# A change to a kernel

A Trainium2 kernel in Tile for eight cores. Each change is traced through the code before it is run; then its result is given, and at the end why.

## The inputs

From the reference program:

~~~python
kernel_name = 'mk_prb_d1_jaxref_r8_a50ee6'
~~~

The reference program's inputs, by name, type and shape, before any split over the cores:

~~~text
L0_attn_x: bfloat16 [4, 512, 128]
L0_attn_ln1_g: bfloat16 [128]
L0_attn_ln1_b: bfloat16 [128]
L0_attn_ln2_g: bfloat16 [128]
L0_attn_ln2_b: bfloat16 [128]
L0_attn_W_qkv: bfloat16 [128, 384]
L0_attn_W_O: bfloat16 [128, 128]
L0_attn_b_O: bfloat16 [128]
L0_attn_W_ug: bfloat16 [128, 256]
L0_attn_b_ug: bfloat16 [256]
L0_attn_B_w: bfloat16 [128, 128]
L0_attn_A: bfloat16 [128]
L0_attn_C_w: bfloat16 [128, 128]
L0_attn_mlp_W1: bfloat16 [128, 512]
L0_attn_mlp_b1: bfloat16 [512]
L0_attn_mlp_W2: bfloat16 [512, 128]
L0_attn_mlp_b2: bfloat16 [128]
L0_ffn_router_ln_w: bfloat16 [128]
L0_ffn_router_ln_b: bfloat16 [128]
L0_ffn_router_w: bfloat16 [128, 8]
L0_ffn_router_b: bfloat16 [8]
L0_ffn_exp_ln_w: bfloat16 [8, 128]
L0_ffn_exp_ln_b: bfloat16 [8, 128]
L0_ffn_w1: bfloat16 [8, 128, 512]
L0_ffn_b1: bfloat16 [8, 512]
L0_ffn_w2: bfloat16 [8, 512, 128]
L0_ffn_b2: bfloat16 [8, 128]
L0_ffn_out_ln_w: bfloat16 [128]
L0_ffn_out_ln_b: bfloat16 [128]
~~~

## The kernel

This version passes the check below. Lines that stand in the diff are not repeated here, as marked.

~~~python
import numpy as np
import ml_dtypes
import concourse.bass as bass
from concourse import mybir
A = mybir.ActivationFunctionType
ALU = mybir.AluOpType
AX = mybir.AxisListType
# ... lines 8 to 13 stand in the diff
    return {"L0_attn_x": (("core_a", "core_b"), None, None)}
def _tables():
    c = np.arange(128)
    ident = np.eye(128, dtype=np.float32)
    qsel = (c[:, None] % 32 == c[None, :] % 32).astype(np.float32)
# ... lines 19 to 26 stand in the diff
    m = np.where(band, 0.0, NEG).astype(np.float32)
    m0 = np.where(band & (kk >= 32), 0.0, NEG).astype(np.float32)
    dyn = np.zeros((2, 128, 514), np.float32)
    for h in range(2):
# ... lines 31 to 195 stand in the diff
            PE.matmul(Sg[g][:], qsel[gs, :], dyn[gs, 0:512], start=True, stop=False, tile_position=(32 * g, 0))
        for b in range(8):
# ... lines 198 to 368 stand in the diff
            DVE.bn_stats(st3[:, t, :], acc[:, t, :])
            DVE.bn_aggr(mv3[:, t, :], st3[:, t, :])
# ... lines 371 to 384 stand in the diff
        DVE.tensor_tensor(fin[:], f[:], s3[:], op=ALU.add)
        every = T([128, 8, 256], BF, "every")
        with tc.collective(replica_groups=[list(range(8))], shared_outs=[every[:]], sems=1) as cc:
# ... lines 388 to 394 stand in the diff
~~~

## The check

Each version is built for the chip and then run in the instruction-level simulator with its race detector on. The run must end, and the outputs must be finite and agree with the reference within bounds. A version can fail by a data race, a semaphore race, a deadlock, NaN or inf, wrong values, a read of memory that it has not written, or a refusal by the build. The simulator fills memory that was never written with NaN and refuses most reads of bytes that still belong to an earlier tile. Tile gives a tile its slot at its first write; tiles of one tag take their slots in the order in which the code first writes them, while other ready work may be reordered; a deadlock over slots is found when the kernel is built.

## Change 1, to the kernel above

~~~diff
--- before.py
+++ after.py
@@ -8,6 +8,7 @@
 BF = mybir.dt.bfloat16
 F32 = mybir.dt.float32
 U32 = mybir.dt.uint32
+ET = mybir.EngineType
 EPS = 1e-5
 NEG = -1.0e30
 def input_shard_spec():
@@ -19,8 +20,8 @@
     hmask = ((c[:, None] // 8) % 4 == np.arange(4)[None, :]).astype(np.float32)
     iota = np.tile(np.arange(8, dtype=np.float32)[None, :], (128, 1))
     j = np.arange(512)
-    sel = (c[:, None] % 32 == 2 * (j[None, :] // 128) + (j[None, :] % 128) // 64).astype(np.float32)
-    cst = np.concatenate([ident, qsel, hmask, iota, sel], axis=1)
+    sel = -(c[:, None] % 32 == 2 * (j[None, :] // 128) + (j[None, :] % 128) // 64).astype(np.float32)
+    cst = np.concatenate([qsel, hmask, iota, sel], axis=1)
     q = c[:, None] % 32
     kk = np.arange(64)[None, :]
     band = (kk > q) & (kk <= q + 32)
@@ -31,165 +32,160 @@
         for b in range(8):
             dyn[h, :, b * 64:(b + 1) * 64] = m0 if (h == 0 and b == 0) else m
         dyn[h, :, 512] = float(h)
-    return cst.astype(ml_dtypes.bfloat16), dyn.astype(ml_dtypes.bfloat16)
+    bf = ml_dtypes.bfloat16
+    return ident.astype(bf), cst.astype(bf), dyn.astype(bf)
 def kernel(tc, ins, outs):
     nc = tc.nc
     I = {k.replace("L0_", ""): v for k, v in ins.items()}
     out = outs[0]
-    cst_np, dyn_np = _tables()
+    id_np, cst_np, dyn_np = _tables()
+    id_d = nc.inline_tensor(id_np, name="id_tab")
     cst_d = nc.inline_tensor(cst_np, name="cst_tab")
     dyn_d = nc.inline_tensor(dyn_np, name="dyn_tab")
-    PE, ACT, DVE, POOL = nc.tensor, nc.scalar, nc.vector, nc.gpsimd
-    with tc.sbuf_pool(name="sb", bufs=1) as sb, tc.psum_pool(name="ps", bufs=1) as ps:
+    PE, ACT, DVE, POOL, SP = nc.tensor, nc.scalar, nc.vector, nc.gpsimd, nc.sync
+    with tc.sbuf_pool(name="sb", bufs=1) as sb, tc.psum_pool(name="ps", bufs=1) as ps, \
+            tc.manual_schedule(engines={ET.PE, ET.Activation, ET.DVE, ET.Pool, ET.SP}):
         def T(shape, dt, name):
             return sb.tile(shape, dt, name=name)
-        pid = nc.sync.partition_id()
+        def bank(tag, bufs, shape=(128, 512), dt=F32, name=None):
+            return ps.tile(list(shape), dt, tag=tag, bufs=bufs, name=name or tag)
+        def vrow(k):
+            return I[k].rearrange("(a d) -> a d", a=1)
+        pid = SP.partition_id()
         half = pid % 2
-        ACT.preload_act_table_set("natural_log_exp_and_others")
+        x0 = I["attn_x"][0]
         x_t = T([128, 4, 128], BF, "x_t")
-        x0 = I["attn_x"][0]
-        nc.sync.dma_start(out=x_t[:, 2:4, :], in_=x0[bass.ds(half * 256, 256), :].rearrange("(a p) d -> p a d", p=128))
-        nc.sync.dma_start(out=x_t[:, 0:2, :], in_=x0[0:256, :].rearrange("(a p) d -> p a d", p=128))
-        cst = T([128, 780], BF, "cst")
-        nc.scalar.dma_start(out=cst[:], in_=cst_d[:, :])
-        ident = cst[:, 0:128]
-        qsel = cst[:, 128:256]
-        sel = cst[:, 268:780]
-        rows = T([128, 128], BF, "rows")
-        POOL.memset(rows[:], 0.0)
-        R = {}
-        r = 0
-        def addrow(name, ap, n, eng, width=128):
-            nonlocal r
-            R[name] = r
-            eng.dma_start(out=rows[r:r + n, 0:width], in_=ap)
-            r += n
-        v1 = lambda k: I[k].rearrange("(a d) -> a d", a=1)
-        addrow("ln1_g", v1("attn_ln1_g"), 1, nc.scalar)
-        addrow("ln1_b", v1("attn_ln1_b"), 1, nc.scalar)
+        ident = T([128, 128], BF, "ident")
+        rows1 = T([2, 128], BF, "rows1")
+        cst = T([128, 652], BF, "cst")
+        ACT.dma_start(out=x_t[:, 0:2, :], in_=x0[0:256, :].rearrange("(p a) d -> p a d", a=2))
+        ACT.dma_start(out=ident[:], in_=id_d[:, :])
+        ACT.dma_start(out=rows1[0:1, :], in_=vrow("attn_ln1_g"))
+        ACT.dma_start(out=rows1[1:2, :], in_=vrow("attn_ln1_b"))
+        SP.dma_start(out=x_t[:, 2:4, :], in_=x0[bass.ds(half * 256, 256), :].rearrange("(p a) d -> p a d", a=2))
         wqkv = T([128, 384], BF, "wqkv")
-        nc.sync.dma_start(out=wqkv[:], in_=I["attn_W_qkv"][:, :])
+        SP.dma_start(out=wqkv[:], in_=I["attn_W_qkv"][:, :])
+        SP.dma_start(out=cst[:], in_=cst_d[:, :])
+        dyn = T([128, 514], BF, "dyn")
+        SP.dma_start(out=dyn[:], in_=dyn_d[bass.ds(half, 1), :, :].rearrange("a p f -> p (a f)"))
         wug = T([128, 256], BF, "wug")
-        nc.sync.dma_start(out=wug[:], in_=I["attn_W_ug"][:, :])
+        SP.dma_start(out=wug[:], in_=I["attn_W_ug"][:, :])
         bw = T([128, 128], BF, "bw")
-        nc.scalar.dma_start(out=bw[:], in_=I["attn_B_w"][:, :])
-        addrow("A", v1("attn_A"), 1, nc.gpsimd)
-        addrow("b_ug", I["attn_b_ug"].rearrange("(a d) -> a d", d=128), 2, nc.gpsimd)
-        addrow("rlw", v1("ffn_router_ln_w"), 1, nc.gpsimd)
-        addrow("rlb", v1("ffn_router_ln_b"), 1, nc.gpsimd)
-        addrow("ew", I["ffn_exp_ln_w"][:, :], 8, nc.gpsimd)
-        addrow("eb", I["ffn_exp_ln_b"][:, :], 8, nc.gpsimd)
-        addrow("b1", I["ffn_b1"].rearrange("e (c i) -> (e c) i", i=128), 32, nc.gpsimd)
-        addrow("rb", v1("ffn_router_b"), 1, nc.gpsimd, width=8)
-        dyn = T([128, 514], BF, "dyn")
-        nc.sync.dma_start(out=dyn[:], in_=dyn_d[bass.ds(half, 1), :, :].rearrange("a p f -> p (a f)"))
-        rw_b = T([128, 8], BF, "rw_b")
-        nc.scalar.dma_start(out=rw_b[:], in_=I["ffn_router_w"][:, :])
+        SP.dma_start(out=bw[:], in_=I["attn_B_w"][:, :])
         w1 = T([128, 8, 512], BF, "w1")
         w2 = T([128, 8, 4, 128], BF, "w2")
         w1v = I["ffn_w1"].rearrange("e h i -> h e i")
-        w2v = I["ffn_w2"].rearrange("e (c i) h -> i e c h", i=128)
-        nc.sync.dma_start(out=w1[:, 0:2, :], in_=w1v[:, 0:2, :])
-        nc.sync.dma_start(out=w2[:, 0:2], in_=w2v[:, 0:2])
+        w2v = I["ffn_w2"].rearrange("e (p c) h -> p e c h", c=4)
+        SP.dma_start(out=w1[:, 0:2, :], in_=w1v[:, 0:2, :])
+        rw_b = T([128, 8], BF, "rw_b")
+        SP.dma_start(out=rw_b[:], in_=I["ffn_router_w"][:, :])
+        SP.dma_start(out=w2[:, 0:2], in_=w2v[:, 0:2])
         wo = T([128, 128], BF, "wo")
-        nc.sync.dma_start(out=wo[:], in_=I["attn_W_O"][:, :])
+        SP.dma_start(out=wo[:], in_=I["attn_W_O"][:, :])
         cw = T([128, 128], BF, "cw")
-        nc.sync.dma_start(out=cw[:], in_=I["attn_C_w"][:, :])
-        addrow("ln2_g", v1("attn_ln2_g"), 1, nc.gpsimd)
-        addrow("ln2_b", v1("attn_ln2_b"), 1, nc.gpsimd)
-        addrow("b_O", v1("attn_b_O"), 1, nc.gpsimd)
-        addrow("mb2", v1("attn_mlp_b2"), 1, nc.gpsimd)
-        addrow("mb1", I["attn_mlp_b1"].rearrange("(c i) -> c i", i=128), 4, nc.gpsimd)
-        b2t = T([8, 128], BF, "b2t")
-        nc.gpsimd.dma_start(out=b2t[:], in_=I["ffn_b2"][:, :])
+        SP.dma_start(out=cw[:], in_=I["attn_C_w"][:, :])
         for e in range(2, 8, 2):
-            nc.sync.dma_start(out=w1[:, e:e + 2, :], in_=w1v[:, e:e + 2, :])
-            nc.sync.dma_start(out=w2[:, e:e + 2], in_=w2v[:, e:e + 2])
-        mw1 = T([128, 512], BF, "mw1")
-        nc.sync.dma_start(out=mw1[:], in_=I["attn_mlp_W1"][:, :])
-        mw2 = T([128, 4, 128], BF, "mw2")
-        nc.sync.dma_start(out=mw2[:], in_=I["attn_mlp_W2"].rearrange("(c i) h -> i c h", i=128))
+            SP.dma_start(out=w1[:, e:e + 2, :], in_=w1v[:, e:e + 2, :])
+            SP.dma_start(out=w2[:, e:e + 2], in_=w2v[:, e:e + 2])
+            if e == 2:
+                mw1 = T([128, 512], BF, "mw1")
+                SP.dma_start(out=mw1[:], in_=I["attn_mlp_W1"][:, :])
+                mw2 = T([128, 4, 128], BF, "mw2")
+                SP.dma_start(out=mw2[:], in_=I["attn_mlp_W2"].rearrange("(p c) h -> p c h", c=4))
         owb = T([128, 2, 128], BF, "owb")
-        nc.sync.dma_start(out=owb[:, 0, :], in_=v1("ffn_out_ln_w").to_broadcast([128, 128]))
-        nc.sync.dma_start(out=owb[:, 1, :], in_=v1("ffn_out_ln_b").to_broadcast([128, 128]))
-        NR = r
-        def bank(tag, bufs, shape=(128, 512), dt=F32, name=None):
-            return ps.tile(list(shape), dt, tag=tag, bufs=bufs, name=name or tag)
-        cf = T([128, 12], F32, "cf")
-        DVE.tensor_copy(cf[:], cst[:, 256:268])
-        hmask, iota = cf[:, 0:4], cf[:, 4:12]
+        SP.dma_start(out=owb[:, 0, :], in_=vrow("ffn_out_ln_w").to_broadcast([128, 128]))
+        SP.dma_start(out=owb[:, 1, :], in_=vrow("ffn_out_ln_b").to_broadcast([128, 128]))
+        rowsB = T([22, 128], BF, "rowsB")
+        rowsC = T([5, 128], BF, "rowsC")
+        RB = dict(rlw=0, rlb=1, A=2, b_ug=3, ew=5, eb=13)
+        RC = dict(ln2_g=0, ln2_b=1, b_O=2, mb2=3, rb=4)
+        POOL.dma_start(out=rowsB[0:1, :], in_=vrow("ffn_router_ln_w"))
+        POOL.dma_start(out=rowsB[1:2, :], in_=vrow("ffn_router_ln_b"))
+        POOL.dma_start(out=rowsB[5:13, :], in_=I["ffn_exp_ln_w"][:, :])
+        POOL.dma_start(out=rowsB[13:21, :], in_=I["ffn_exp_ln_b"][:, :])
+        POOL.dma_start(out=rowsB[2:3, :], in_=vrow("attn_A"))
+        POOL.dma_start(out=rowsB[3:5, :], in_=I["attn_b_ug"].rearrange("(a d) -> a d", d=128))
+        b1r = T([8, 512], BF, "b1r")
         epst = T([128, 4], F32, "epst")
         DVE.memset(epst[:, 0:1], EPS)
         DVE.memset(epst[:, 1:2], EPS * EPS)
         DVE.memset(epst[:, 2:4], -0.5)
+        DVE.memset(rowsC[:], 0.0)
+        ones = T([1, 256], BF, "ones")
+        DVE.memset(ones[:], 1.0)
+        mx = T([128, 4, 32], BF, "mx")
+        DVE.memset(mx[:], 0.0)
+        va = T([128, 4, 16, 9], BF, "va")
+        POOL.memset(va[:], 1.0)
         st = T([128, 4, 6], F32, "st")
         mv = T([128, 4, 2], F32, "mv")
         rA = T([128, 4], F32, "rA")
         r1 = T([128, 2], F32, "r1")
-        for h in (1, 0):
+        xhf = T([128, 2, 128], F32, "xhf")
+        xhb = T([128, 2, 128], BF, "xhb")
+        def stats(h):
             for t in (2 * h, 2 * h + 1):
                 DVE.bn_stats(st[:, t, :], x_t[:, t, :])
                 DVE.bn_aggr(mv[:, t, :], st[:, t, :])
             lnv = T([128, 2], F32, f"lnv{h}")
             ACT.activation(lnv[:], mv[:, 2 * h:2 * h + 2, 1], A.Ln, scale=1.0 + EPS, bias=epst[:, 1:2])
             ACT.activation(rA[:, 2 * h:2 * h + 2], lnv[:], A.Exp, scale=-0.5)
+        stats(0)
+        identf = T([128, 128], F32, "identf")
+        POOL.tensor_copy(identf[:], ident[:])
+        for t in (1, 0):
+            DVE.tensor_scalar(xhb[:, t, :], x_t[:, t, :], mv[:, t, 0:1], rA[:, t:t + 1], op0=ALU.subtract, op1=ALU.mult)
+        stats(1)
         lnv1 = T([128, 2], F32, "lnv1")
         ACT.activation(lnv1[:], mv[:, 2:4, 1], A.Ln, scale=1.0, bias=epst[:, 0:1])
         ACT.activation(r1[:], lnv1[:], A.Exp, scale=-0.5)
-        colp = bank("m", 2, (128, 128), BF, "colp")
-        PE.transpose(colp[:], rows[:], ident)
-        cols = T([128, 128], F32, "cols")
-        DVE.tensor_copy(cols[:], colp[:])
-        def col(name, j=0):
-            return cols[:, R[name] + j:R[name] + j + 1]
-        xhf = T([128, 2, 128], F32, "xhf")
-        xhb = T([128, 2, 128], BF, "xhb")
-        identf = T([128, 128], F32, "identf")
-        POOL.tensor_copy(identf[:], ident)
+        colp = bank("m", 2, (128, 2), BF, "colp")
+        PE.transpose(colp[:], rows1[:], ident[0:2, 0:2])
+        xTp = bank("a", 4, (128, 2, 128), BF, "xTp")
+        for t in (1, 0):
+            PE.transpose(xTp[:, t, :], xhb[:, t, :], ident[:])
+        xTo = bank("a", 4, (128, 2, 128), F32, "xTo")
         for t in range(2):
             DVE.tensor_scalar(xhf[:, t, :], x_t[:, 2 + t, :], mv[:, 2 + t, 0:1], rA[:, 2 + t:3 + t], op0=ALU.subtract, op1=ALU.mult)
-        for t in range(2):
-            DVE.tensor_scalar(xhb[:, t, :], x_t[:, t, :], mv[:, t, 0:1], rA[:, t:t + 1], op0=ALU.subtract, op1=ALU.mult)
-        xn = T([128, 2, 128], BF, "xn")
-        for t in range(2):
-            POOL.tensor_scalar(xn[:, t, :], x_t[:, 2 + t, :], mv[:, 2 + t, 0:1], r1[:, t:t + 1], op0=ALU.subtract, op1=ALU.mult)
-        xTo = bank("m", 2, (128, 256), F32, "xTo")
-        for t in range(2):
-            PE.transpose(xTo[:, t * 128:(t + 1) * 128], xhf[:, t, :], identf[:])
-        xTp = bank("m", 2, (128, 256), BF, "xTp")
-        for t in range(2):
-            PE.transpose(xTp[:, t * 128:(t + 1) * 128], xhb[:, t, :], ident)
+            PE.transpose(xTo[:, t, :], xhf[:, t, :], identf[:])
+        cols1 = T([128, 2], F32, "cols1")
+        DVE.tensor_copy(cols1[:], colp[:])
         xa = T([128, 512], BF, "xa")
-        DVE.tensor_scalar(xa[:, 256:512], xTo[:], col("ln1_g"), col("ln1_b"), op0=ALU.mult, op1=ALU.add)
-        DVE.tensor_scalar(xa[:, 0:256], xTp[:], col("ln1_g"), col("ln1_b"), op0=ALU.mult, op1=ALU.add)
-        xr = T([128, 256], F32, "xr")
-        DVE.tensor_scalar(xr[:], xTo[:], col("rlw"), col("rlb"), op0=ALU.mult, op1=ALU.add)
+        nat = lambda ap: ap.rearrange("p (q a) -> p a q", a=2)
+        DVE.tensor_scalar(nat(xa[:, 0:256]), xTp[:], cols1[:, 0:1], cols1[:, 1:2], op0=ALU.mult, op1=ALU.add)
+        DVE.tensor_scalar(nat(xa[:, 256:512]), xTo[:], cols1[:, 0:1], cols1[:, 1:2], op0=ALU.mult, op1=ALU.add)
         xhT = T([128, 256], BF, "xhT")
-        ACT.copy(xhT[:], xTo[:])
+        ACT.copy(xhT[:], xTo[:].rearrange("p a q -> p (a q)"))
         qp = bank("a", 4, (128, 256), F32, "qp")
         PE.matmul(qp[:], wqkv[:, 0:128], xa[:, 256:512], start=True, stop=True)
         kp = bank("a", 4, (128, 288), F32, "kp")
         PE.matmul(kp[:], wqkv[:, 128:256], xa[:, 224:512], start=True, stop=True)
-        vp = bank("a", 4, (128, 4, 128), F32, "vp")
+        colBp = bank("m", 2, (128, 22), BF, "colBp")
+        PE.transpose(colBp[:], rowsB[0:22, :], ident[0:22, 0:22])
+        cf = T([128, 12], F32, "cf")
+        POOL.tensor_copy(cf[:], cst[:, 128:140])
+        hmask, iota = cf[:, 0:4], cf[:, 4:12]
+        qsel = cst[:, 0:128]
+        sel = cst[:, 140:652]
+        qe = T([128, 8, 4, 32], BF, "qe")
+        qv = qp[:].rearrange("p (b q) -> p b q", q=32)
+        kT = T([128, 288], BF, "kT")
+        for h4 in (0, 1):
+            ACT.mul(qe[:, :, h4, :], qv, hmask[:, h4:h4 + 1])
+        for h4 in (2, 3):
+            DVE.tensor_scalar(qe[:, :, h4, :], qv, hmask[:, h4:h4 + 1], None, op0=ALU.mult)
+        DVE.tensor_copy(kT[:], kp[:])
+        vp = bank("m", 2, (128, 4, 128), F32, "vp")
         for b in range(8):
             c0 = (b % 2) * 64
             PE.matmul(vp[c0:c0 + 64, b // 2, :], xa[:, 224 + 32 * b:288 + 32 * b], wqkv[:, 256:384], start=True, stop=True, tile_position=(0, c0))
-        qe = T([128, 8, 4, 32], BF, "qe")
-        for h4 in range(4):
-            o = qe[:, :, h4, :]
-            i = qp[:].rearrange("p (b q) -> p b q", q=32)
-            if h4 % 2 == 0:
-                ACT.mul(o, i, hmask[:, h4:h4 + 1])
-            else:
-                DVE.tensor_scalar(o, i, hmask[:, h4:h4 + 1], None, op0=ALU.mult)
-        kT = T([128, 288], BF, "kT")
-        DVE.tensor_copy(kT[:], kp[:])
-        va = T([128, 4, 16, 9], BF, "va")
-        POOL.memset(va[:], 1.0)
-        for p in range(4):
-            ACT.copy(va[:, p, :, 0:8], vp[:, p, :].rearrange("p (h d) -> p h d", d=8))
-        mx = T([128, 4, 32], BF, "mx")
-        POOL.memset(mx[:], 0.0)
+        cols = T([128, 22], F32, "cols")
+        DVE.tensor_copy(cols[:], colBp[:])
+        def col(name, j=0):
+            return cols[:, RB[name] + j:RB[name] + j + 1]
+        xr = T([128, 256], F32, "xr")
+        DVE.tensor_scalar(xr[:], xTo[:].rearrange("p a q -> p (a q)"), col("rlw"), col("rlb"), op0=ALU.mult, op1=ALU.add)
+        ACT.copy(va[:, :, :, 0:8], vp[:].rearrange("p b (h d) -> p b h d", d=8))
         Sg = [bank("a", 4, (128, 512), F32, f"S{g}") for g in range(4)]
         for g in range(4):
             gs = slice(32 * g, 32 * g + 32)
@@ -198,171 +194,210 @@
             for g in range(4):
                 gs = slice(32 * g, 32 * g + 32)
                 PE.matmul(Sg[g][:, b * 64:(b + 1) * 64], qe[gs, b, :, :].rearrange("p h q -> p (h q)"), kT[gs, b * 32:b * 32 + 64], start=False, stop=(b == 7), tile_position=(32 * g, 0))
-        for g in range(4):
-            DVE.tensor_reduce(mx[:, g, 0:8], Sg[g][:].rearrange("p (b k) -> p b k", k=64), axis=AX.X, op=ALU.max)
-        mxp = bank("m", 2, (128, 128), BF, "mxp")
-        PE.transpose(mxp[:], mx[:].rearrange("p g c -> p (g c)"), ident)
-        nmx = T([128, 128], BF, "nmx")
-        DVE.tensor_scalar(nmx[:], mxp[:], -1.0, None, op0=ALU.mult)
+        POOL.dma_start(out=b1r[:], in_=I["ffn_b1"][:, :])
+        wdr = T([128, 128], BF, "wdr")
+        POOL.tensor_tensor(wdr[:], bw[:], wug[:, 0:128], op=ALU.add)
+        rwf = T([128, 8], F32, "rwf")
+        POOL.tensor_copy(rwf[:], rw_b[:])
+        flag = T([128, 1], F32, "flag")
+        POOL.tensor_copy(flag[:], dyn[:, 512:513])
+        POOL.dma_start(out=rowsC[4:5, 0:8], in_=vrow("ffn_router_b"))
+        xes, hes = {}, {}
+        def prep(e):
+            xe = sb.tile([128, 256], BF, tag="xe", bufs=3, name=f"xe{e}")
+            POOL.tensor_scalar(xe[:], xhT[:], col("ew", e), col("eb", e), op0=ALU.mult, op1=ALU.add)
+            hes[e] = sb.tile([128, 4, 256], BF, tag="he", bufs=8, name=f"he{e}")
+            xes[e] = xe
+        def up(e, j):
+            hp = bank("h", 2, (128, 2, 256), F32, "hp")
+            for c in range(2):
+                cc = 2 * j + c
+                PE.matmul(hp[:, c, :], b1r[0:8, cc::4], ident[0:8, e:e + 1].to_broadcast([8, 256]), start=True, stop=False)
+                PE.matmul(hp[:, c, :], w1[:, e, cc::4], xes[e][:], start=False, stop=True)
+            ACT.activation(hes[e][:, 2 * j:2 * j + 2, :], hp[:], A.Gelu)
+        prep(0)
+        prep(1)
+        ib = lambda n, r: ident[0:n, r:r + 1].to_broadcast([n, 128])
+        dp = bank("m", 2, (128, 512), F32, "dp")
+        PE.matmul(dp[:], rowsB[0:22, :], ident[0:22, RB["b_ug"]:RB["b_ug"] + 1].to_broadcast([22, 512]), start=True, stop=False) if False else None
+        PE.matmul(dp[:], wdr[:], xa[:], start=True, stop=False)
+        bug = T([22, 128], BF, "bug")
+        PE.matmul(dp[:], rowsB[0:22, :], ident[0:22, RB["b_ug"]:RB["b_ug"] + 1].to_broadcast([22, 512]), start=False, stop=True)
+        lp = bank("m", 2, (128, 2, 8), F32, "lp")
+        for t in range(2):
+            PE.matmul(lp[:, t, :], xr[:, t * 128:(t + 1) * 128], rwf[:], start=True, stop=False)
+            PE.matmul(lp[:, t, :], ib(5, RC["rb"]), rowsC[:, 0:8], start=False, stop=True)
+        up(0, 0)
+        up(0, 1)
         pT = T([128, 4, 4, 128], BF, "pT")
-        Tg = [bank("a", 4, (128, 4, 128), F32, f"ST{g}") for g in range(4)]
+        mxT = T([128, 128], BF, "mxT")
+        mxp = bank("h", 2, (128, 128), F32, "mxp")
+        Tg = []
         for g in range(4):
             gs = slice(32 * g, 32 * g + 32)
+            DVE.tensor_reduce(mx[:, g, 0:8], Sg[g][:].rearrange("p (b k) -> p b k", k=64), axis=AX.X, op=ALU.max)
+            PE.matmul(mxp[gs, :], mx[:, g, :], ident[:], start=True, stop=True, tile_position=(0, 32 * g))
+            Tg.append(bank("a", 4, (128, 4, 128), F32, f"ST{g}"))
             for p in range(4):
                 PE.matmul(Tg[g][:, p, :], dyn[gs, p * 128:(p + 1) * 128], qsel[gs, :], start=(p == 0), stop=False, tile_position=(32 * g, 0))
-        for b in range(8):
-            for g in range(4):
-                gs = slice(32 * g, 32 * g + 32)
+            for b in range(8):
                 c0 = (b % 2) * 64
                 PE.matmul(Tg[g][c0:c0 + 64, b // 2, :], kT[gs, b * 32:b * 32 + 64], qe[gs, b, :, :].rearrange("p h q -> p (h q)"), start=False, stop=False, tile_position=(32 * g, c0))
-        for p in range(4):
-            for g in range(4):
-                gs = slice(32 * g, 32 * g + 32)
-                PE.matmul(Tg[g][:, p, :], sel[gs, p * 128:(p + 1) * 128], nmx[gs, :], start=False, stop=(p == 3), tile_position=(32 * g, 0))
+            DVE.tensor_copy(mxT[gs, :], mxp[gs, :])
+            for p in range(4):
+                PE.matmul(Tg[g][:, p, :], sel[gs, p * 128:(p + 1) * 128], mxT[gs, :], start=False, stop=(p == 3), tile_position=(32 * g, 0))
+            ACT.activation(pT[:, g, :, :], Tg[g][:], A.Exp, scale=float(8 ** -0.5))
+        sT0 = T([128, 256], F32, "sT0")
+        s0 = T([128, 1], F32, "s0")
+        sT = T([128, 256], BF, "sT")
+        DVE.tensor_tensor_scan(sT0[:], col("A").to_broadcast([128, 256]), dp[:, 0:256], 0.0, op0=ALU.mult, op1=ALU.add)
+        DVE.tensor_scalar(s0[:], sT0[:, 255:256], flag[:], None, op0=ALU.mult)
+        DVE.tensor_tensor_scan(sT[:], col("A").to_broadcast([128, 256]), dp[:, 256:512], s0[:], op0=ALU.mult, op1=ALU.add)
+        ov = bank("a", 4, (128, 2, 16, 9), F32, "ov")
         for g in range(4):
-            ACT.activation(pT[:, g, :, :], Tg[g][:], A.Exp, scale=float(8 ** -0.5))
-        ov = bank("a", 4, (128, 2, 16, 9), F32, "ov")
-        for b in range(8):
-            rs = slice((b % 2) * 64, (b % 2) * 64 + 64)
-            cp = (b % 4) * 32
-            for h in range(16):
-                g, h4 = h // 4, h % 4
-                PE.matmul(ov[cp:cp + 32, b // 4, h, :], pT[rs, g, b // 2, h4 * 32:h4 * 32 + 32], va[rs, b // 2, h, :], start=True, stop=True, tile_position=((b % 2) * 64, cp))
+            for h4 in range(4):
+                for b in range(8):
+                    rs = slice((b % 2) * 64, (b % 2) * 64 + 64)
+                    cp = (b % 4) * 32
+                    h = 4 * g + h4
+                    PE.matmul(ov[cp:cp + 32, b // 4, h, :], pT[rs, g, b // 2, h4 * 32:h4 * 32 + 32], va[rs, b // 2, h, :], start=True, stop=True, tile_position=((b % 2) * 64, cp))
+        lg = T([128, 2, 8], F32, "lg")
+        DVE.tensor_copy(lg[:], lp[:])
+        m8 = T([128, 2, 8], F32, "m8")
+        i8 = T([128, 2, 8], U32, "i8")
+        for t in range(2):
+            DVE.max(m8[:, t, :], lg[:, t, :])
+            DVE.max_index(i8[:, t, :], m8[:, t, :], lg[:, t, :])
+        gp = bank("m", 2, (128, 2, 128), F32, "gp")
+        for t in range(2):
+            PE.matmul(gp[:, t, :], xa[:, 256 + t:512:2], wug[:, 128:256], start=True, stop=False)
+            PE.matmul(gp[:, t, :], ib(22, RB["b_ug"] + 1), rowsB[0:22, :], start=False, stop=True)
+        dm = T([128, 2], F32, "dm")
+        POOL.tensor_tensor(dm[:], m8[:, :, 0], m8[:, :, 1], op=ALU.subtract)
+        idf = T([128, 2, 2], F32, "idf")
+        POOL.tensor_copy(idf[:], i8[:, :, 0:2])
+        tg = T([128, 2], F32, "tg")
+        ACT.activation(tg[:], dm[:], A.Tanh, scale=0.5)
+        th = T([128, 2, 128], F32, "th")
+        ACT.activation(th[:], gp[:], A.Tanh, scale=0.5)
         rec = T([128, 2, 16], F32, "rec")
         DVE.reciprocal(rec[:], ov[:, :, :, 8])
         ob = T([128, 2, 128], BF, "ob")
+        oTp = bank("m", 2, (128, 256), BF, "oTp")
         for t in range(2):
             DVE.tensor_tensor(ob[:, t, :].rearrange("p (h d) -> p h d", d=8), ov[:, t, :, 0:8], rec[:, t, :].unsqueeze(2).to_broadcast([128, 16, 8]), op=ALU.mult)
-        oTp = bank("m", 2, (128, 256), BF, "oTp")
-        for t in range(2):
-            PE.transpose(oTp[:, t * 128:(t + 1) * 128], ob[:, t, :], ident)
+            PE.transpose(oTp[:, t * 128:(t + 1) * 128], ob[:, t, :], ident[:])
         oT = T([128, 256], BF, "oT")
         DVE.tensor_copy(oT[:], oTp[:])
-        wdr = T([128, 128], BF, "wdr")
-        POOL.tensor_tensor(wdr[:], bw[:], wug[:, 0:128], op=ALU.add)
-        dp = bank("m", 2, (128, 512), F32, "dp")
-        PE.matmul(dp[:], wdr[:], xa[:], start=True, stop=True)
-        dr = T([128, 512], F32, "dr")
-        flag = T([128, 1], F32, "flag")
-        POOL.tensor_copy(flag[:], dyn[:, 512:513])
-        DVE.tensor_scalar(dr[:, 0:256], dp[:, 0:256], col("b_ug"), flag[:], op0=ALU.add, op1=ALU.mult)
-        DVE.tensor_scalar(dr[:, 256:512], dp[:, 256:512], col("b_ug"), None, op0=ALU.add)
-        sT = T([128, 512], BF, "sT")
-        DVE.tensor_tensor_scan(sT[:], col("A").to_broadcast([128, 512]), dr[:], 0.0, op0=ALU.mult, op1=ALU.add)
-        gp = bank("m", 2, (128, 2, 128), F32, "gp")
-        ib = lambda name, j=0: ident[0:NR, R[name] + j:R[name] + j + 1].to_broadcast([NR, 128])
-        for t in range(2):
-            PE.matmul(gp[:, t, :], xa[:, 256 + t * 128:384 + t * 128], wug[:, 128:256], start=True, stop=False)
-            PE.matmul(gp[:, t, :], ib("b_ug", 1), rows[0:NR, :], start=False, stop=True)
-        ACT.preload_act_table_set("gelu_and_others")
-        th = T([128, 2, 128], F32, "th")
-        ACT.activation(th[:], gp[:], A.Tanh, scale=0.5)
+        xn = T([128, 2, 128], BF, "xn")
+        for t in range(2):
+            POOL.tensor_scalar(xn[:, t, :], x_t[:, 2 + t, :], mv[:, 2 + t, 0:1], r1[:, t:t + 1], op0=ALU.subtract, op1=ALU.mult)
+        POOL.dma_start(out=rowsC[0:1, :], in_=vrow("attn_ln2_g"))
+        POOL.dma_start(out=rowsC[1:2, :], in_=vrow("attn_ln2_b"))
+        POOL.dma_start(out=rowsC[2:3, :], in_=vrow("attn_b_O"))
+        POOL.dma_start(out=rowsC[3:4, :], in_=vrow("attn_mlp_b2"))
+        mb1r = T([1, 512], BF, "mb1r")
+        POOL.dma_start(out=mb1r[:], in_=vrow("attn_mlp_b1"))
+        b2t = T([8, 128], BF, "b2t")
+        POOL.dma_start(out=b2t[:], in_=I["ffn_b2"][:, :])
+        prep(2)
         woc = T([128, 2, 2, 128], BF, "woc")
         POOL.tensor_scalar(woc[:, 0, 0, :], wo[:], 0.5, None, op0=ALU.mult)
         POOL.tensor_scalar(woc[:, 0, 1, :], wo[:], 0.5, None, op0=ALU.mult)
         POOL.tensor_scalar(woc[:, 1, 0, :], cw[:], 0.5, None, op0=ALU.mult)
         POOL.tensor_scalar(woc[:, 1, 1, :], cw[:], -0.5, None, op0=ALU.mult)
-        halfid = T([128, 1], BF, "halfid")
-        POOL.tensor_scalar(halfid[:], ident[:, R["b_O"]:R["b_O"] + 1], 0.5, None, op0=ALU.mult)
+        halfid = T([5, 1], BF, "halfid")
+        POOL.tensor_scalar(halfid[:], ident[0:5, RC["b_O"]:RC["b_O"] + 1], 0.5, None, op0=ALU.mult)
+        gw = T([128, 2, 2], F32, "gw")
+        POOL.tensor_scalar(gw[:, :, 0], tg[:], 0.5, 0.5, op0=ALU.mult, op1=ALU.add)
+        POOL.tensor_scalar(gw[:, :, 1], tg[:], -0.5, 0.5, op0=ALU.mult, op1=ALU.add)
+        prep(3)
         pm = bank("a", 4, (128, 2, 2, 128), F32, "pm")
         for t in range(2):
-            ts = slice(t * 128, (t + 1) * 128)
             o2 = pm[:, t, :, :].rearrange("p a d -> p (a d)")
-            PE.matmul(o2, sT[:, 256 + t * 128:384 + t * 128], woc[:, 1].rearrange("p a d -> p (a d)"), start=True, stop=False)
-            PE.matmul(pm[:, t, :, :], halfid[0:NR, :].to_broadcast([NR, 128]), rows[0:NR, :].unsqueeze(1).to_broadcast([NR, 2, 128]), start=False, stop=False)
-            PE.matmul(pm[:, t, 0, :], ident, xn[:, t, :], start=False, stop=False)
-            PE.matmul(o2, oT[:, ts], woc[:, 0].rearrange("p a d -> p (a d)"), start=False, stop=True)
+            PE.matmul(o2, sT[:, t::2], woc[:, 1].rearrange("p a d -> p (a d)"), start=True, stop=False)
+            PE.matmul(pm[:, t, :, :], halfid[0:5, :].to_broadcast([5, 128]), rowsC[0:5, :].unsqueeze(1).to_broadcast([5, 2, 128]), start=False, stop=False)
+            PE.matmul(pm[:, t, 0, :], ident[:], xn[:, t, :], start=False, stop=False)
+        up(1, 0)
+        up(1, 1)
+        for t in range(2):
+            o2 = pm[:, t, :, :].rearrange("p a d -> p (a d)")
+            PE.matmul(o2, oT[:, t::2], woc[:, 0].rearrange("p a d -> p (a d)"), start=False, stop=True)
         x1 = T([128, 2, 128], F32, "x1")
+        st2 = T([128, 2, 6], F32, "st2")
+        mv2 = T([128, 2, 2], F32, "mv2")
         for t in range(2):
             DVE.tensor_tensor(x1[:, t, :], pm[:, t, 1, :], th[:, t, :], op=ALU.mult)
             DVE.tensor_tensor(x1[:, t, :], pm[:, t, 0, :], x1[:, t, :], op=ALU.add)
-        st2 = T([128, 2, 6], F32, "st2")
-        mv2 = T([128, 2, 2], F32, "mv2")
-        for t in range(2):
             DVE.bn_stats(st2[:, t, :], x1[:, t, :])
             DVE.bn_aggr(mv2[:, t, :], st2[:, t, :])
         rr2 = T([128, 2], F32, "rr2")
         POOL.tensor_scalar(rr2[:], mv2[:, :, 1], EPS, None, op0=ALU.add)
         POOL.tensor_tensor(rr2[:], rr2[:], epst[:, 2:4], op=ALU.pow)
-        hb = T([128, 2, 128], BF, "hb")
-        for t in range(2):
-            DVE.tensor_scalar(hb[:, t, :], x1[:, t, :], mv2[:, t, 0:1], rr2[:, t:t + 1], op0=ALU.subtract, op1=ALU.mult)
-        hTp = bank("m", 2, (128, 256), BF, "hTp")
-        for t in range(2):
-            PE.transpose(hTp[:, t * 128:(t + 1) * 128], hb[:, t, :], ident)
-        hT = T([128, 256], BF, "hT")
-        DVE.tensor_scalar(hT[:], hTp[:], col("ln2_g"), col("ln2_b"), op0=ALU.mult, op1=ALU.add)
-        mh = T([128, 4, 256], BF, "mh")
-        for j in range(2):
-            hp = bank("a", 4, (128, 2, 256), F32, "mhp")
-            PE.matmul(hp[:], rows[0:NR, :], ident[0:NR, R["mb1"] + 2 * j:R["mb1"] + 2 * j + 2].unsqueeze(2).to_broadcast([NR, 2, 256]), start=True, stop=False)
-            for c in range(2):
-                PE.matmul(hp[:, c, :], mw1[:, (2 * j + c) * 128:(2 * j + c + 1) * 128], hT[:], start=False, stop=(c == 1))
-            ACT.activation(mh[:, 2 * j:2 * j + 2, :], hp[:], A.Gelu)
-        mo = bank("a", 4, (128, 2, 128), F32, "mo")
-        for t in range(2):
-            for c in range(4):
-                PE.matmul(mo[:, t, :], mh[:, c, t * 128:(t + 1) * 128], mw2[:, c, :], start=(c == 0), stop=False)
-            PE.matmul(mo[:, t, :], ib("mb2"), rows[0:NR, :], start=False, stop=True)
-        xx1 = T([128, 2, 128], F32, "xx1")
-        POOL.tensor_tensor(xx1[:], x1[:], x_t[:, 2:4, :], op=ALU.add)
-        rwf = T([128, 8], F32, "rwf")
-        POOL.tensor_copy(rwf[:], rw_b[:])
-        lp = bank("m", 2, (128, 2, 8), F32, "lp")
-        for t in range(2):
-            PE.matmul(lp[:, t, :], xr[:, t * 128:(t + 1) * 128], rwf[:], start=True, stop=False)
-            PE.matmul(lp[:, t, :], ib("rb"), rows[0:NR, 0:8], start=False, stop=True)
-        lg = T([128, 2, 8], F32, "lg")
-        DVE.tensor_copy(lg[:], lp[:])
-        m8 = T([128, 2, 8], F32, "m8")
-        i8 = T([128, 2, 8], U32, "i8")
-        for t in range(2):
-            DVE.max(m8[:, t, :], lg[:, t, :])
-            DVE.max_index(i8[:, t, :], m8[:, t, :], lg[:, t, :])
-        idf = T([128, 2, 2], F32, "idf")
-        POOL.tensor_copy(idf[:], i8[:, :, 0:2])
-        dm = T([128, 2], F32, "dm")
-        POOL.tensor_tensor(dm[:], m8[:, :, 0], m8[:, :, 1], op=ALU.subtract)
-        tg = T([128, 2], F32, "tg")
-        ACT.activation(tg[:], dm[:], A.Tanh, scale=0.5)
-        gw = T([128, 2, 2], F32, "gw")
-        POOL.tensor_scalar(gw[:, :, 0], tg[:], 0.5, 0.5, op0=ALU.mult, op1=ALU.add)
-        POOL.tensor_scalar(gw[:, :, 1], tg[:], -0.5, 0.5, op0=ALU.mult, op1=ALU.add)
+        colCp = bank("m", 2, (128, 5), BF, "colCp")
+        PE.transpose(colCp[:, 0:4], rowsC[0:4, :], ident[0:4, 0:4])
+        colC = T([128, 5], F32, "colC")
+        DVE.tensor_copy(colC[:, 0:4], colCp[:, 0:4])
         oh = T([128, 2, 2, 8], F32, "oh")
         gate = T([128, 2, 8], F32, "gate")
         for t in range(2):
             for k in range(2):
                 DVE.tensor_scalar(oh[:, t, k, :], iota, idf[:, t, k:k + 1], gw[:, t, k:k + 1], op0=ALU.is_equal, op1=ALU.mult)
-        POOL.tensor_tensor(gate[:], oh[:, :, 0, :], oh[:, :, 1, :], op=ALU.add)
+        DVE.tensor_tensor(gate[:], oh[:, :, 0, :], oh[:, :, 1, :], op=ALU.add)
         gateb = T([128, 2, 8], BF, "gateb")
-        POOL.tensor_copy(gateb[:], gate[:])
+        DVE.tensor_copy(gateb[:], gate[:])
+        up(2, 0)
+        up(2, 1)
         gTp = bank("m", 2, (8, 256), BF, "gTp")
         for t in range(2):
-            PE.transpose(gTp[:, t * 128:(t + 1) * 128], gateb[:, t, :], ident)
+            PE.transpose(gTp[:, t * 128:(t + 1) * 128], gateb[:, t, :], ident[:])
+        hb = T([128, 2, 128], BF, "hb")
+        hTp = bank("m", 2, (128, 256), BF, "hTp")
+        for t in range(2):
+            DVE.tensor_scalar(hb[:, t, :], x1[:, t, :], mv2[:, t, 0:1], rr2[:, t:t + 1], op0=ALU.subtract, op1=ALU.mult)
+            PE.transpose(hTp[:, t * 128:(t + 1) * 128], hb[:, t, :], ident[:])
+        hT = T([128, 256], BF, "hT")
+        DVE.tensor_scalar(hT[:], hTp[:], colC[:, 0:1], colC[:, 1:2], op0=ALU.mult, op1=ALU.add)
         gT = T([8, 256], BF, "gT")
         DVE.tensor_copy(gT[:], gTp[:])
         acc = T([128, 2, 128], F32, "acc")
         bp = bank("m", 2, (128, 2, 128), F32, "bp")
         for t in range(2):
             PE.matmul(bp[:, t, :], gT[:, t * 128:(t + 1) * 128], b2t[:], start=True, stop=True)
-        ACT.copy(acc[:], bp[:])
-        for e in range(8):
-            xe = sb.tile([128, 256], BF, tag="xe", bufs=3, name=f"xe{e}")
-            POOL.tensor_scalar(xe[:], xhT[:], col("ew", e), col("eb", e), op0=ALU.mult, op1=ALU.add)
-            he = sb.tile([128, 4, 256], BF, tag="he", bufs=3, name=f"he{e}")
-            for j in range(2):
-                hp = bank("h", 2, (128, 2, 256), F32, "hp")
-                k = R["b1"] + 4 * e + 2 * j
-                PE.matmul(hp[:], rows[0:NR, :], ident[0:NR, k:k + 2].unsqueeze(2).to_broadcast([NR, 2, 256]), start=True, stop=False)
-                for c in range(2):
-                    PE.matmul(hp[:, c, :], w1[:, e, (2 * j + c) * 128:(2 * j + c + 1) * 128], xe[:], start=False, stop=(c == 1))
-                ACT.activation(he[:, 2 * j:2 * j + 2, :], hp[:], A.Gelu)
+        DVE.tensor_copy(acc[:], bp[:])
+        def down(e):
             eo = bank("m", 2, (128, 2, 128), F32, "eo")
             for t in range(2):
                 for c in range(4):
-                    PE.matmul(eo[:, t, :], he[:, c, t * 128:(t + 1) * 128], w2[:, e, c, :], start=(c == 0), stop=(c == 3))
+                    PE.matmul(eo[:, t, :], hes[e][:, c, t * 128:(t + 1) * 128], w2[:, e, c, :], start=(c == 0), stop=(c == 3))
             for t in range(2):
                 DVE.scalar_tensor_tensor(acc[:, t, :], eo[:, t, :], gate[:, t, e:e + 1], acc[:, t, :], op0=ALU.mult, op1=ALU.add)
+        for e in range(3, 8):
+            if e < 7:
+                prep(e + 1)
+            up(e, 0)
+            up(e, 1)
+            down(e - 3)
+        mh = T([128, 4, 256], BF, "mh")
+        for j in range(2):
+            hp = bank("h", 2, (128, 2, 256), F32, "mhp")
+            for c in range(2):
+                cc = 2 * j + c
+                PE.matmul(hp[:, c, :], mb1r[0:1, cc::4], ones[:], start=True, stop=False)
+                PE.matmul(hp[:, c, :], mw1[:, cc::4], hT[:], start=False, stop=True)
+            ACT.activation(mh[:, 2 * j:2 * j + 2, :], hp[:], A.Gelu)
+        for e in range(5, 8):
+            down(e)
+        xx1 = T([128, 2, 128], F32, "xx1")
+        obf = owb[:, 1, :].unsqueeze(1).to_broadcast([128, 2, 128])
+        owf = owb[:, 0, :].unsqueeze(1).to_broadcast([128, 2, 128])
+        POOL.tensor_tensor(xx1[:], x1[:], x_t[:, 2:4, :], op=ALU.add)
+        POOL.tensor_tensor(xx1[:], xx1[:], obf, op=ALU.add)
+        mo = bank("a", 4, (128, 2, 128), F32, "mo")
+        for t in range(2):
+            for c in range(4):
+                PE.matmul(mo[:, t, :], mh[:, c, t * 128:(t + 1) * 128], mw2[:, c, :], start=(c == 0), stop=False)
+            PE.matmul(mo[:, t, :], ib(5, RC["mb2"]), rowsC[:], start=False, stop=True)
         st3 = T([128, 2, 6], F32, "st3")
         mv3 = T([128, 2, 2], F32, "mv3")
         for t in range(2):
@@ -371,14 +406,10 @@
         rr3 = T([128, 2], F32, "rr3")
         POOL.tensor_scalar(rr3[:], mv3[:, :, 1], EPS, None, op0=ALU.add)
         POOL.tensor_tensor(rr3[:], rr3[:], epst[:, 2:4], op=ALU.pow)
+        s3 = T([128, 2, 128], F32, "s3")
+        DVE.tensor_tensor(s3[:], mo[:], xx1[:], op=ALU.add)
         f = T([128, 2, 128], F32, "f")
         fin = T([128, 2, 128], BF, "fin")
-        owf = owb[:, 0, :].unsqueeze(1).to_broadcast([128, 2, 128])
-        obf = owb[:, 1, :].unsqueeze(1).to_broadcast([128, 2, 128])
-        s2 = T([128, 2, 128], F32, "s2")
-        POOL.tensor_tensor(s2[:], xx1[:], obf, op=ALU.add)
-        s3 = T([128, 2, 128], F32, "s3")
-        DVE.tensor_tensor(s3[:], mo[:], s2[:], op=ALU.add)
         for t in range(2):
             DVE.tensor_scalar(f[:, t, :], acc[:, t, :], mv3[:, t, 0:1], rr3[:, t:t + 1], op0=ALU.subtract, op1=ALU.mult)
         DVE.tensor_tensor(f[:], f[:], owf, op=ALU.mult)
@@ -388,7 +419,6 @@
             (recv,) = cc.sems
             inc = cc.remote_dma_broadcast_einops(every[:], fin[:].rearrange("p a d -> p (a d)"), remote_sem=recv, repeat="R p f -> S p R f")
             cc.wait_inc(recv, inc, acquire=[every[:]])
-        ov_ = out.rearrange("b (h a p) d -> p (b h) a d", h=2, a=2)
-        ev = every[:].rearrange("p r (a d) -> p r a d", a=2)
-        nc.sync.dma_start(out=ov_[:, 0:4], in_=ev[:, 0:4])
-        nc.scalar.dma_start(out=ov_[:, 4:8], in_=ev[:, 4:8])
+        ov_ = out.rearrange("b (h p a) d -> p (b h) (a d)", h=2, a=2)
+        SP.dma_start(out=ov_[:, 0:4], in_=every[:, 0:4])
+        ACT.dma_start(out=ov_[:, 4:8], in_=every[:, 4:8])
~~~

### Trace

1. The diff, hunk by hunk.
   - Header: adds `ET = mybir.EngineType`.
   - Tables: `sel` is negated, the identity leaves `cst` (780 columns become 652) and gets its own array; `_tables` returns three arrays.
   - Setup: `tc.manual_schedule` over five engines. The 128-row `rows` tile, memset to 0, is replaced by `rows1` [2], `rowsB` [22], `rowsC` [5], `b1r` [8] and `mb1r` [1]. Token layout goes from "(a p)" to "(p a)".
   - Front: PSUM users `colp`, `colBp`, `xTp`, `xTo`, `vp` on tags m and a. `xa` is written through `nat`.
   - Attention: `mxp` moves to tag h, and the max is transposed per group by matmul. `prep` and `up` are interleaved, and the `ov` loop is reordered.
   - Scan: two scans with `s0`, and the bias through a matmul into `dp`.
   - FFN: `down(e)` lags `up(e)` by three. `he` gets 8 buffers. The MLP uses tag h.
   - Tail: `s3` moved, and the output view is "(h p a)".

2. Table slices. `cst` is qsel 0:128, hmask 128:132, iota 132:140, sel 140:652. The reads are `cst[:, 128:140]`, `cst[:, 0:128]` and `cst[:, 140:652]`, and 140 + 512 = 652. In `sel = -(...).astype(np.float32)` the call binds before the minus, so the negation acts on floats and gives -1. The old code negated the maximum and used a positive `sel`; the new one uses `mxT` unnegated. The signs agree.

3. Token order. `x_t[p, a]` now holds token 2p+a. `nat(xa[:, 0:256])` is "p (q a) -> p a q", so transposed column (t, q) lands at 2q+t, which is natural order for the causal blocks and the scan. Later reads undo it: `xa[:, 256 + t:512:2]`, `sT[:, t::2]`, `oT[:, t::2]`. `xhT` and `xr` keep tile order and are read by `t * 128`. The output view uses "(h p a)". For the weights, `w2` row p*4+c pairs with `w1[:, e, cc::4]`, and `b1r[0:8, cc::4]` follows it. The layout closes.

4. PSUM slots. Tags a 4, m 2 and h 2 make 8 banks.
   - Tag a runs xTp, xTo, qp, kp, S0..S3, ST0..ST3, ov, pm, mo. S0..S3 take all four slots, so they need `xTo` free; its last reader is `xr` on DVE, which waits for `cols`, hence for the `colBp` transpose, which PE issues before the S matmuls. ST0 needs only the reduction for g=0. ov needs the first Exp.
   - Tag m runs colp, colBp, vp, dp, lp, gp, oTp, colCp, gTp, hTp, bp, eo. vp waits for `cols1`, dp for `cols`, lp for the `va` copy, gp for both scans, oTp for the `lg` copy, colCp for `th`. Each of those readers is issued on its engine without needing the later tile.
   - Tag h: `mxp` takes the slot of the first `hp`, freed by its Gelu, which ACT issues before the Exps. `up(1, 0)` takes the slot of the second.

   No cycle appears.

5. SBUF slots. `xe` has 3 buffers. `prep(3)` needs `xe0`, last read by `up(0, 1)`, issued earlier on PE. `prep(4)`, at e=3, needs `xe1`, whose reads in `up(1, 1)` are also earlier. `he` has a slot for each of the eight experts, so `down(e - 3)` always finds its tile.

6. Accumulation bits. In `up`, group c=0 ends before c=1 starts, so the clear by the second start, which covers the whole bank × quadrants in the Trainium skill's PSUM page, harms no open group. `Tg[g]` starts only at p=0. `mxp[gs, :]` uses one quadrant per g, with one start each.

7. Row tiles in `ov`. Could the new order put two row tiles on one bank × quadrant? Even b uses rows 0 with cp 0 or 64; odd b uses rows 64 with cp 32 or 96. Each quadrant sees one row tile only. This closes by the indices.

8. Small row tiles: who writes each row before it is read?
   - `rows1` [2]: rows 0 and 1 both come by DMA.
   - `rowsC` [5]: `DVE.memset(rowsC[:], 0.0)` covers it. The early `lp` read finds row 4 loaded in columns 0:8 and zeros elsewhere.
   - `b1r`, `mb1r` and `b2t` are loaded whole.
   - `rowsB` is `T([22, 128], BF, "rowsB")`. The DMAs write 0:1, 1:2, 5:13, 13:21, 2:3 and 3:5. The union is rows 0..20: 1 + 1 + 8 + 8 + 1 + 2 = 21 rows.

   Row 21 has no writer so far.

9. Does anything else fill row 21 of `rowsB`? The removed `POOL.memset(rows[:], 0.0)` covered the old common tile. The new memsets name `epst`, `rowsC`, `ones`, `mx` and `va`; none names `rowsB`. `RB = dict(rlw=0, rlb=1, A=2, b_ug=3, ew=5, eb=13)` ends at 13 + 8 = 21 exclusive. So row 21 stays unwritten.

10. Is row 21 read? Yes, first in `PE.transpose(colBp[:], rowsB[0:22, :], ident[0:22, 0:22])`, which takes 22 partitions. Then `DVE.tensor_copy(cols[:], colBp[:])` copies all 22 columns. The `dp` bias matmul contracts over `rowsB[0:22, :]` against an identity column; its row 21 coefficient is 0, but 0 × NaN is NaN, so the zero does not excuse the row, and the `gp` bias with `ib(22, RB["b_ug"] + 1)` reads it likewise. The bytes belong to `rowsB`, whose pool has one buffer under its own name, so no earlier tile lent them data; they are simply never written. The read happens on every core and every schedule.

11. Remaining places. The line ending `if False else None` issues no instruction, and `bug` is never accessed. `DVE.tensor_tensor(x1..., pm, th)` has one PSUM input, as does `s3`. GpSimd operands (`xhT`, `cols`, `tg`, `i8`, `mv`) are all in SBUF, which respects the ban on GpSimd touching PSUM. `flag[:]` is copied from `dyn` before `s0` uses it.

12. Weighing. Orders, slots and layouts hold. The certain fault is row 21 of `rowsB`: 22 rows are read, 21 are written. The first meeting is the `colBp` transpose, an early PE instruction, and it comes before any output exists. The cause is a read of never-written memory. The same bytes would show as NaN through `cols`, so a report as NaN is the near alternative. The forecast is a failure by the unwritten read.

Verdict before the run: it reads memory that it has not written, or goes out of bounds (chance of passing: 4 in 100).

### Result

The version produced NaN or inf.

~~~text
concourse.bass_interp.WorkerFailure: Worker process crashed during simulation: 1 (exit code 1), 2 (exit code 1), 3 (exit code 1), 4 (exit code 1), 5 (exit code 1), 6 (exit code 1), 7 (exit code 1), 8 (exit code 1)
Worker 1 raised bass_rust.NonfiniteError: colBp_213 has 128 nan elements, 4.545454545454546%
(The other workers' errors are in this exception's `raised`, and on stderr.)
~~~

## Trying a fix

Steps 8 to 10 found it. The 128 NaN elements of `colBp`, 4.545454545454546% or one column in 22, are row 21 of `rowsB`. A memset before the row DMAs supplies it and keeps the even width 22. Separately, step 6 missed `pm`'s interleaved starts; that is mended too.

~~~diff
--- before.py
+++ after.py
@@ -97,4 +97,5 @@
         SP.dma_start(out=owb[:, 1, :], in_=vrow("ffn_out_ln_b").to_broadcast([128, 128]))
         rowsB = T([22, 128], BF, "rowsB")
+        POOL.memset(rowsB[:], 0.0)
         rowsC = T([5, 128], BF, "rowsC")
         RB = dict(rlw=0, rlb=1, A=2, b_ug=3, ew=5, eb=13)
@@ -316,5 +317,5 @@
         for t in range(2):
             o2 = pm[:, t, :, :].rearrange("p a d -> p (a d)")
-            PE.matmul(o2, sT[:, t::2], woc[:, 1].rearrange("p a d -> p (a d)"), start=True, stop=False)
+            PE.matmul(o2, sT[:, t::2], woc[:, 1].rearrange("p a d -> p (a d)"), start=(t == 0), stop=False)
             PE.matmul(pm[:, t, :, :], halfid[0:5, :].to_broadcast([5, 128]), rowsC[0:5, :].unsqueeze(1).to_broadcast([5, 2, 128]), start=False, stop=False)
             PE.matmul(pm[:, t, 0, :], ident[:], xn[:, t, :], start=False, stop=False)
~~~

All 22 rows are written before the transpose, and the DMAs wait for the memset. In `pm`, 512 fp32 in one bank, the start at t=1 cleared the bits of t=0 before its `oT` matmul, which would then overwrite. With `start=(t == 0)` the t=1 columns still find clear bits and the t=0 sum survives. A further fault hidden by the NaN remains the main risk; the layouts and remaining groups close by recount. Chance of passing: 85 in 100.

The patched version stopped with an error in the simulator.

~~~text
concourse.bass_interp.WorkerFailure: Worker process crashed during simulation: 1 (exit code 1), 2 (exit code 1), 3 (exit code 1), 4 (exit code 1), 5 (exit code 1), 6 (exit code 1), 7 (exit code 1), 8 (exit code 1)
Worker 1 raised RuntimeError: I-614: start=False matmul into pm_594 outside an open accumulation group in that PSUM bank (none started, already stopped, or the data belongs to another group): missing start=True?
(The other workers' errors are in this exception's `raised`, and on stderr.)
~~~

### A second try, on top of the first

The run shows that the NaN in `colBp` is gone; what shows now comes from the first try's `pm` patch, which fell short. The message names a start=False matmul into `pm_594` with no open group. After that patch the bank holds one group, opened at t=0 for both halves. The loop with `oT[:, t::2]` runs after `up(1, 1)`: its t=0 matmul has `stop=True` and closes the group, so its t=1 matmul, with `start=False`, finds it already stopped. A separate start for t=1 is no cure, since it clears the whole bank's bits while the t=0 sum is unfinished. The stop has to sit on the last matmul of the shared group only, as `Tg` does with `stop=(p == 3)`.

~~~diff
--- before.py
+++ after.py
@@ -324,5 +324,5 @@
         for t in range(2):
             o2 = pm[:, t, :, :].rearrange("p a d -> p (a d)")
-            PE.matmul(o2, oT[:, t::2], woc[:, 0].rearrange("p a d -> p (a d)"), start=False, stop=True)
+            PE.matmul(o2, oT[:, t::2], woc[:, 0].rearrange("p a d -> p (a d)"), start=False, stop=(t == 1))
         x1 = T([128, 2, 128], F32, "x1")
         st2 = T([128, 2, 6], F32, "st2")
~~~

The `pm` bank now has one start, at t=0, and one stop, at the last t=1 matmul, with every matmul between them inside the group. This is the shape `Tg` already uses, and its readers come after the whole loop. The t=1 half is overwritten first because its bits are clear. The remaining risk is a later fault that neither run reached, in the experts, the MLP or the tail; the recount found none there. Chance of passing: 87 in 100.

The patched version passed the check.

The run confirms that all 22 rows of `rowsB` are written before use and that `pm` works as one group; the patched version was not run on a chip. Together the edits cure both faults, though the last one alone moves only a stop flag, which has no observable effect on trn2 by the Trainium skill's PSUM page. The `rowsB` DMAs now wait for the memset. The original two `pm` starts were never simulated.

## Why change 1 failed

The rule for `rowsB` is the check's: never-written memory is filled with NaN. The removed `POOL.memset(rows[:], 0.0)` had covered the spare rows of the old tile. Column 21 of `cols` is never used: `col("eb", 7)` is column 20. In `dp` and `gp`, row 21 meets an identity coefficient of 0. On a chip finite leftover bytes would change no result; NaN or inf would not drop out.

`pm` has a second rule, from the Trainium skill's PSUM page: a matmul with a start clears the written-bits of its whole bank over the quadrants it writes. A second start before the first sum ends makes that sum's next matmul overwrite instead of add. The kernel before the change finished each `t` in turn, which protected it. The simulator adds that, among matmuls that write the same quadrants, a stop closes the bank's group, so a group that they share takes one start and one stop.

The trace in hindsight. Steps 8 to 10 decided it. The report came as NaN, which step 12 named as the near alternative; only the kind of failure in its forecast was wrong. Step 10's matmuls into `dp` and `gp` were not run, because the simulator stopped earlier. Step 6 is incomplete: it omits `pm`, whose second start comes before either final `oT` matmul, and step 12's count of one certain fault leaves it out too. With two starts the t=0 result would likely be wrong on a chip as well. No run had that pair of starts with row 21 written: the first try had already changed it, and the patched version keeps a single start and a single stop.

To carry over. When a zeroed shared tile is split into smaller ones without a memset, list the rows that anything writes and compare them with every read range. A zero coefficient does not hide a NaN row in a matmul. When a loop of accumulations is split in two, check that no bank gets a second start over the same quadrants before its first sum there ends.
